# A change to a kernel

A Trainium2 kernel in raw Bass. Each change is traced through the code before it is run; then its result is given, and at the end why.

## The inputs

From the reference program:

~~~python
kernel_name = 'mk_xattn_ffn_d4_seqx_r8_39cdc7'
~~~

The reference program's inputs, by name, type and shape:

~~~text
x: float32 [8, 256, 128]
ctx_2048: float32 [8, 256, 256]
mask_BxS2_if0: int32 [8, 256]
mask_BxS2_fk1: float32 [8, 256]
L0_xattn_Wq: float32 [128, 1024]
L0_xattn_Wkv: float32 [256, 2048]
L0_xattn_null_kv: float32 [2, 64]
L0_xattn_Wout: float32 [1024, 128]
L0_xattn_ln_scale: float32 [128]
L0_xattn_ln_bias: float32 [128]
L0_ffn_W_r: float32 [128, 128]
L0_ffn_W_k: float32 [128, 128]
L0_ffn_W_v: float32 [128, 128]
L0_ffn_mu_r: float32 [128]
L0_ffn_mu_k: float32 [128]
L1_xattn_W_in: float32 [128, 128]
L1_xattn_b_in: float32 [128]
L1_xattn_g_res: float32 [128]
L1_xattn_g_init: float32 [256]
L1_ffn_weight: float32 [128, 128]
L1_ffn_aux_weight1: float32 [128, 128]
L1_ffn_aux_weight2: float32 [128, 128]
L1_ffn_bias: float32 [128]
L2_xattn_w_qkv: float32 [384, 128]
L2_xattn_w_proj: float32 [128, 128]
L2_xattn_b_proj: float32 [128]
L2_ffn_router_w: float32 [8, 128]
L2_ffn_w1_w: float32 [8, 512, 128]
L2_ffn_w1_b: float32 [8, 512]
L2_ffn_w2_w: float32 [8, 128, 512]
L2_ffn_w2_b: float32 [8, 128]
L2_ffn_wg_w: float32 [8, 512, 128]
L2_ffn_wg_b: float32 [8, 512]
L3_xattn_W_src: float32 [256, 256]
L3_xattn_b_src: float32 [256]
L3_xattn_W_tgt: float32 [128, 128]
L3_xattn_b_tgt: float32 [128]
L3_xattn_W_out: float32 [128, 256]
L3_xattn_b_out: float32 [128]
L3_ffn_router_w: float32 [128, 8]
L3_ffn_router_b: float32 [8]
L3_ffn_sw1: float32 [128, 256]
L3_ffn_sb1: float32 [256]
L3_ffn_sw2: float32 [256, 128]
L3_ffn_sb2: float32 [128]
L3_ffn_rw1: float32 [8, 128, 256]
L3_ffn_rb1: float32 [8, 256]
L3_ffn_rw2: float32 [8, 256, 128]
L3_ffn_rb2: float32 [8, 128]
~~~

## The kernel

This version passes the check below. Parts that the changes do not touch are left out, as marked.

~~~python
from contextlib import ExitStack
import numpy as np
import concourse.bass as bass
from concourse import mybir
F32 = mybir.dt.float32
F32R = mybir.dt.float32r
BF16 = mybir.dt.bfloat16
I32 = mybir.dt.int32
ALU = mybir.AluOpType
ACT = mybir.ActivationFunctionType
AX = mybir.AxisListType
P = 128
B, T, D = 8, 256, 128
CTX = 256
PAIRS = B // 2
TT = T // P
NT = 2 * TT
N = 2 * T
EPS = 1e-5
EPS_OUT = 1e-6
GH = 4
RING = 3
H0, D0 = 16, 64
H2, D2 = 16, 8
H3, D3 = 8, 16
NE = 8
# ... lines 27 to 30 left out
E3 = NE + 1
NEG = -1.0e30
SLOT2, SLOT3 = 32, 64
MASKROW = 48
MROW = P - 1
class Attn:
# ... lines 37 to 43 stand in the diff
A2 = Attn("L2", H2 // GH, 2, float(D2) ** -0.5, MROW)
A3 = Attn("L3", H3 // GH, 1, float(D3) ** -0.5, MROW)
def order(a):
    for q in range(2):
        yield "project", 0, q
        yield "take", 0, q
# ... lines 50 to 61 left out
    for u in range(a.groups):
        near, far = u + 1 < a.groups, u + 2 < a.groups
        for step in STEPS_OF[a.name].split():
# ... lines 65 to 74 left out
            elif kind == "tail":
                if late and late[0][0] == "tail":
                    yield late.pop(0)
            elif kind in ("scores", "turn"):
                if near:
                    yield kind, u + 1, n
            elif far:
# ... lines 82 to 88 stand in the diff
          "values0 tail0 exp3 split1",
}
EARLY = [("wq0", H0 * D0), ("ident", P), ("wk0", 2 * H0 * D0), ("wv0", 2 * H0 * D0),
         ("tri", 2 * T), ("decay", 2 * T), ("iota", T), ("srow", 2), ("nkcol", 1), ("esum", 4 * 32),
         ("nullv", H0 // 2 * P), ("wout0", H0 // 2 * D), ("sel0", H0 // 2 * P), ("wcT", D),
         ("a1", D), ("a2", D)]
# ... lines 95 to 103 left out
def signals():
    s = {}
    s.update(w_early=0, w_late=0, rows=0, pl=0, pre_dve=0, pre_pe=0, pre_act=0, pre_pool=0)
    s.update(x_in=16, ctx_in=64)
    s.update(stored=16, x_out=1)
    s.update(dve=0, pool=0)
    s.update(mv=8, rs=8, xn=8 * NT, tr=8, xT=8)
    s.update(p_ss=1, p_rp=1, p_hp=1, p_eq=1, p_bd=1, p_bds=1, p_pb=1, p_g=1, p_dep=1, p_deps=1,
             p_pd=1, p_pds=1)
# ... lines 113 to 117 left out
    s.update(L0act=2 * 2 * A0.groups, L0qkr=2 * A0.groups, L0v=8, L0ve=8, L0o=A0.groups, L0oe=A0.groups,
             L0nul=2, L0pn=2, L0rr=2, L0r=8, L0rm=8, L0y=2, L0ys=2, L0yr=2, L0yx=2, L0init=1, xlb=1)
    s.update(f_a=1, f_r=1, f_k=1, f_rp=1, f_kp=1, f_th=1, f_kr=1, f_ka=1, f_v=1)
    s.update(L1w=1, L1y=1, L1fy=1, L1fb=1, L1ft=1)
    s.update(L2bp=2 * A2.groups, L2k=A2.groups, L2q=GH * A2.groups, L2v=1, L2ve=4, L2ext=1,
             L2init=1, L2xb=1)
    s.update(L3tm=2 * A3.groups, L3bp=2 * A3.groups,
             L3k=2 * A3.groups, L3q=GH * A3.groups, L3v=1, L3vt=1, L3ve=1, L3mask=1, L3xb=1)
# ... lines 126 to 131 left out
    s.update(g_zg=ne2, g_z1=ne2, g_gl=ne2, g_h=ne2, g_y=ne2, g_ty=NE, g_acc=NE)
    s.update(h_z=ne3, h_h=ne3, h_y=ne3, h_ty=E3, h_acc=E3)
    s.update(w_in0=64, w_in1=64, sb2x=1)
    return s
def program(nc, t, steps):
    sig = signals()
    sig.update(dve=steps[0], pool=steps[1])
    made = {}
    with ExitStack() as ctx:
        def sb(name, shape, dt=F32, where=None):
            return (where or ctx).enter_context(nc.sbuf_tensor(name + "_sb", shape, dt))
        S = {n: ctx.enter_context(nc.semaphore(n + "_sem")) for n in sig}
# ... lines 144 to 147 left out
        xb = sb("xb", [P, NT, D])
        xn = sb("xn", [P, NT, D])
        xnT = sb("xnT", [P, N])
        ctxT = sb("ctxT", [P, 2, 2, T])
# ... lines 152 to 154 left out
        pdb = sb("pdb", [P, NT, D])
        st6 = sb("st6", [P, NT, 6])
        mv = sb("mv", [P, NT, 2])
        rs = sb("rs", [P, NT])
# ... lines 159 to 165 left out
        wn0 = sb("wn0", [P, P])
        nvw = sb("nvw", [P, D])
        wc = sb("wc", [P, D])
        nm = sb("nm", [P, 2, TT, GH])
        nmS = sb("nmS", [P, 2, TT, P])
# ... lines 171 to 173 left out
        tmp = sb("tmp", [P, N])
# ... lines 175 to 188 left out
        pn = sb("pn", [P, T])
        rr = sb("rr", [P, T])
# ... lines 191 to 193 left out
        with region() as part:
            qk0 = sb("qk0", [P, RING, GH, 2, T + 2], F32, part)
            qkr0 = sb("qkr0", [P, 2, 2, 2, T + 2], F32R, part)
            v0 = sb("v0", [P, 2, TT, H0 * D0], F32, part)
            with region() as early:
                eqb = sb("eqb", [P, 2, TT, T], BF16, early)
                bds = sb("bds", [P, NT, P], BF16, early)
            oT0 = sb("oT0", [P, H0 // 2, T], F32, part)
# ... lines 202 to 217 left out
        gsel = hb[:, 0:2, :].rearrange("p s (b t) -> p s b t", b=2)
        dep = gl[:, 1, :].rearrange("p (n d) -> p n d", n=NT)
# ... lines 220 to 225 left out
        bank = [ctx.enter_context(nc.psum_tensor(f"bank{i}", [P, 512], F32)) for i in range(8)]
        SB_, TB, OB, PJ, PX = bank[0:2], bank[2:4], bank[4:6], bank[6], bank[7]
# ... lines 228 to 241 left out
        def four(ap):
            return ap.rearrange("p (n d) -> p n d", n=NT)
# ... lines 244 to 250 left out
        def _(sp):
            def load_pair(i, first):
                sp.dma_start(xin[:, :, :], t["x"][i].rearrange("p (n d) -> p n d", n=NT)).then_inc(S["x_in"], 16)
                sp.dma_start(ctxT[:, :, :, :], t["ctxT"][i].rearrange("p (k b j) -> p k b j", k=2, b=2)).then_inc(S["ctx_in"], 16)
                sp.dma_start(ctxN[:, :, :], t["ctxN"][i].rearrange("p (n d) -> p n d", n=NT)).then_inc(S["ctx_in"], 16)
                sp.dma_start(maskB[:, :], t["maskrow"][i].broadcast_to([P, N])).then_inc(S["ctx_in"], 16)
                sp.dma_start(maskC[:, :], t["maskcol"][i]).then_inc(S["ctx_in"], 16)
# ... lines 258 to 260 left out
            for n, c in ROWS:
                sp.dma_start(r[n][:, :], t["row_" + n].broadcast_to([P, c])).then_inc(S["rows"], 16)
# ... lines 263 to 265 left out
            with sp.Fori(0, PAIRS) as it:
# ... lines 267 to 269 left out
                def rows_of_maxima(a):
                    for u in range(a.groups):
                        sp.wait_ge(S[a.name + "mte"], at_cut(a.name + "mte", u + 1))
                        dst, src = stack_row(a, u)
                        sp.dma_start(dst, src).then_inc(S[a.name + "mrow"], 16)
# ... lines 275 to 291 left out
                sp.dma_start(t["out"][it].rearrange("p (n d) -> p n d", n=NT), xb[:, :, :]).then_inc(S["stored"], 16)
            sp.wait_ge(S["stored"], 16 * (PAIRS + 1))
            sp.wait_ge(S["x_in"], 16 * (PAIRS + 1))
            sp.wait_ge(S["ctx_in"], 64 * (PAIRS + 1))
        @block.tensor
        def _(pe):
            mm = nc.tensor.matmul
            ident = w["ident"]
            pe.wait_ge(S["w_early"], 16 * len(EARLY))
            pe.wait_ge(S["pre_dve"], 1)
            for p in range(2):
                for q in range(2):
                    m = mm(bank[0][:, p * B:(p + 1) * B], w["tri"][:, q * T + p * P:q * T + (p + 1) * P],
                           plf[:, q, :], start=(p == 0 and q == 0), stop=(q == 1), skip_group_check=True)
            m.then_inc(S["pre_pe"], 1)
            for q in range(H0 // 2):
                m = mm(bank[1][:, 0:D], w["nullv"][:, q * P:(q + 1) * P], w["wout0"][:, q * D:(q + 1) * D],
                       start=(q == 0), stop=(q == H0 // 2 - 1))
            m.then_inc(S["pre_pe"], 1)
            mm(bank[2][:, 0:D], w["a1"][:, :], w["wcT"][:, :], start=True, stop=True).then_inc(S["pre_pe"], 1)
            pe.wait_ge(S["pre_act"], 1)
            mm(bank[3][:, 0:D], wcomb[:, :], w["a2"][:, :], start=True, stop=True).then_inc(S["pre_pe"], 1)
            with pe.Fori(0, PAIRS) as it:
                regs = turn(pe, it)
                def at(name, n=None):
                    return count(pe, regs, name, n)
                def norm_transposes(part):
                    for n in range(NT):
                        pe.wait_ge(S["xn"], at("xn", NT * part + n + 1))
                        m = pe.transpose(PX[:, n * P:(n + 1) * P], xn[:, n, :], ident[:, :])
                    m.then_inc(S["tr"], 1)
                def depool_1():
                    pe.wait_ge(S["p_eq"], at("p_eq"))
                    for b in range(2):
                        for q in range(TT):
                            for p in range(2):
                                m = mm(SB_[0][:, (b * TT + q) * P:(b * TT + q + 1) * P],
                                       eqb[:, b, p, q * P:(q + 1) * P], oneb[:, :],
                                       start=(b == q == p == 0), stop=(p == 1), skip_group_check=True)
                    m.then_inc(S["p_bd"], 1)
                    pe.wait_ge(S["p_hp"], at("p_hp"))
# ... lines 333 to 339 stand in the diff
                def depool_2():
                    pe.wait_ge(S["p_bds"], at("p_bds"))
                    for b in range(2):
                        for q in range(TT):
                            m = mm(SB_[1][:, b * T:(b + 1) * T], bds[:, b * TT + q, :], trib[:, q, :],
                                   start=(b == q == 0), stop=(q == 1), skip_group_check=True)
                    m.then_inc(S["p_pb"], 1)
                def depool_3():
                    pe.wait_ge(S["p_g"], at("p_g"))
                    pe.wait_ge(S["p_deps"], at("p_deps"))
# ... lines 350 to 356 stand in the diff
                def project0(u, q):
                    b, pair = u // A0.gpb, 2 * (u % A0.gpb) + q
                    cols = slice(pair * P, (pair + 1) * P)
                    n = 2 * u + q
                    if n:
                        pe.wait_ge(S["L0act"], at("L0act", 2 * n))
                        pe.wait_ge(S["L0qkr"], at("L0qkr", n))
                    mm(PJ[:, 0:T], w["wq0"][:, cols], xnT[:, b * T:(b + 1) * T], start=True, stop=True)
# ... lines 365 to 390 left out
                def scores(a, u, c):
                    for i in range(TT):
# ... lines 393 to 395 left out
                        dst = SB_[n % 2]
# ... lines 397 to 416 left out
                def turn_maxima(a, u):
# ... lines 418 to 420 left out
                    if a is A0 and u == a.gpb + 2:
                        pe.wait_ge(S["L0yx"], at("L0yx", 1))
                    for i in range(TT):
                        src = nmS[:, u // a.gpb, i, u % a.gpb:P:32] if a is A0 else nm[:, u % 2, i, :]
                        m = pe.transpose(PX[0:GH, i * P:(i + 1) * P], src, ident[:, :])
                    m.then_inc(S[a.name + "mt"], 1)
                def scores_T(a, u, h, c):
# ... lines 428 to 432 left out
                    dst = TB[n % 2]
# ... lines 434 to 443 left out
                def values(a, u, h):
# ... lines 445 to 447 left out
                    if a is A0:
                        if u:
                            pe.wait_ge(S["L0oe"], at("L0oe", u))
# ... lines 451 to 459 left out
                        if b and g == 0:
                            pe.wait_ge(S["L0rm"], at("L0rm", 4))
# ... lines 462 to 466 left out
                        m.then_inc(S["L0pv"], 1)
# ... lines 468 to 472 left out
                    s, first = g // of_set, g % of_set == 0
                    for j in range(2):
                        for c in range(GH):
                            m = mm(OB[0][32 * c:32 * c + 32, s * T:(s + 1) * T], vv[:, b, 2 * h + j, GH * g + c, :],
                                   pbuf[:, buf, c, j * T:(j + 1) * T], start=(first and h == j == 0),
# ... lines 478 to 507 stand in the diff
                        pe.wait_ge(S[n + "oe"], at(n + "oe", b + 1))
                        if b:
                            pe.wait_ge(S[n + "yx"], at(n + "yx", b))
                        for i in range(TT):
                            for s in range(2):
                                m = pe.transpose(OB[1][:, (2 * i + s) * P:(2 * i + s + 1) * P],
                                                 oe[:, s * T + i * P:s * T + (i + 1) * P], ident[:, :])
                        m.then_inc(S[n + "tn"], 1)
                    elif phase == 1:
# ... lines 517 to 520 left out
                    else:
                        pe.wait_ge(S[n + "ont"], at(n + "ont", b + 1))
                        wo = w["wp2"] if a is A2 else w["wo3"]
                        for i in range(TT):
                            dst = OB[1][:, i * P:(i + 1) * P]
# ... lines 526 to 532 left out
                def attention(a, project, before, tail):
                    for step, u, n in order(a):
                        if step == "project":
                            project(u, n)
                        elif step == "scores":
                            scores(a, u, n)
                        elif step == "before":
                            before()
                        elif step == "turn":
                            turn_maxima(a, u)
                        elif step == "exp":
                            scores_T(a, u, n // GH, n % GH)
                        elif step == "values":
# ... lines 546 to 565 stand in the diff
                               start=(n == 0), stop=True, skip_group_check=True)
                    m.then_inc(S["L2v"], 1)
                    pe.wait_ge(S["L2ve"], at("L2ve", 4))
                    pe.wait_ge(S["L2ext"], at("L2ext"))
                def values3():
                    for n in range(NT):
                        for k in range(2):
                            m = mm(TB[0][:, n * P:(n + 1) * P], ctxT[:, k, n // TT, (n % TT) * P:(n % TT + 1) * P],
                                   w["wv3"][:, k * D:(k + 1) * D], start=(n == k == 0), stop=(k == 1),
                                   skip_group_check=True)
                    m.then_inc(S["L3v"], 1)
                    pe.wait_ge(S["L3ve"], at("L3ve"))
                def tokens_by(lhs, wgt, dst, name):
                    for n in range(NT):
                        m = mm(dst[:, n * P:(n + 1) * P], lhs[:, n * P:(n + 1) * P], wgt, start=(n == 0), stop=True,
                               skip_group_check=True)
                    m.then_inc(S[name], 1)
                def route(part, n, rt_):
                    pe.wait_ge(S["xT"], at("xT", part + 1))
                    for k in range(NT):
                        m = mm(PJ[:, k * NE:(k + 1) * NE], xnT[:, k * P:(k + 1) * P], rt_[:, :], start=(k == 0),
                               stop=True, skip_group_check=True)
                    m.then_inc(S[n + "lg"], 1)
                def gate_bias(n, b2):
                    pe.wait_ge(S[n + "gate"], at(n + "gate"))
                    for k in range(NT):
                        m = pe.transpose(PX[0:NE, k * P:(k + 1) * P], gates[:, k, :], ident[:, :])
                    m.then_inc(S[n + "gt"], 1)
                    pe.wait_ge(S[n + "gts"], at(n + "gts"))
                    for k in range(NT):
# ... lines 596 to 609 stand in the diff
                mm(TB[0][:, :], w["wk"][:, :], xk, start=True, stop=True).then_inc(S["f_kp"], 1)
                pe.wait_ge(S["f_r"], at("f_r"))
                tokens_by(xr, w["wr"][:, :], SB_[0], "f_rp")
                pe.wait_ge(S["f_ka"], at("f_ka"))
                tokens_by(ka, w["wv"][:, :], SB_[1], "f_v")
# ... lines 615 to 617 left out
                tokens_by(xnT, win[:, :], SB_[0], "L1y")
# ... lines 619 to 627 left out
                def expert_out2(n):
# ... lines 629 to 632 left out
                    for k in range(NT):
                        m = mm(OB[e % 2][:, k * P:(k + 1) * P], hb[:, n % 3, k * P:(k + 1) * P],
                               stream[:, e % 2, 2, f * P:(f + 1) * P], start=(f == 0 and k == 0), stop=(f == FT2 - 1),
                               skip_group_check=True)
# ... lines 637 to 660 left out
                def expert_out3(n):
# ... lines 662 to 665 left out
                    for k in range(NT):
                        m = mm(OB[e % 2][:, k * P:(k + 1) * P], hb[:, n % 3, k * P:(k + 1) * P],
                               w["fw2"][:, n * D:(n + 1) * D], start=(f == 0 and k == 0), stop=(f == FT3 - 1),
                               skip_group_check=True)
# ... lines 670 to 681 left out
        def _(act):
            f = nc.scalar.activation
            act.wait_ge(S["pre_pe"], 3)
            f(wcomb[:, :], bank[2][:, 0:D], ACT.Copy).then_inc(S["pre_act"], 1)
            with act.Fori(0, PAIRS) as it:
                regs = turn(act, it)
                def at(name, n=None):
                    return count(act, regs, name, n)
                def norm_out(part):
                    act.wait_ge(S["tr"], at("tr", part + 1))
                    f(xnT[:, :], PX[:, :], ACT.Copy).then_inc(S["xT"], 1)
                def turned(a, u):
# ... lines 694 to 696 left out
                    f((mT if a is A0 else mTr)[:, :], PX[0:GH, 0:T], ACT.Copy).then_inc(S[a.name + "mte"], 1)
                def exps(a, u, n):
# ... lines 699 to 703 left out
                    f(pbuf[:, j % 2, n % GH, :], TB[k % 2][:, :], ACT.Exp, scale=a.scale).then_inc(S[a.name + "p"], 1)
                def take0(u, q):
                    n = 2 * u + q
                    act.wait_ge(S["L0proj"], at("L0proj", n + 1))
                    if u >= RING:
                        act.wait_ge(S["L0st"], at("L0st", A0.items * (u - RING + 1)))
# ... lines 710 to 713 left out
                def take2(u, q):
# ... lines 715 to 719 left out
                    if q == 0:
                        f(bpart[0][:, 0:T], PJ[:, 0:T], ACT.Copy, scale=gb[:, 0:1]).then_inc(S["L2bp"], 1)
# ... lines 722 to 734 left out
                def attention(a, take, before, tail):
                    for step, u, n in order(a):
                        if step == "take":
                            take(u, n)
                        elif step == "before":
                            before()
                        elif step == "turn":
                            turned(a, u)
                        elif step == "exp":
# ... lines 744 to 756 stand in the diff
                        for k in range(2):
                            dst = v2[:, b, 2:4, :, 9 * k:9 * k + D2].rearrange("p j (s k c) d -> p j s k c d", s=2, k=2)[:, :, :, k]
                            src = TB[0][:, b * T:(b + 1) * T].rearrange("p (j s k c d) -> p j s k c d", j=2, s=2, k=2, c=4)[:, :, :, k]
# ... lines 760 to 765 stand in the diff
                    f(pn[:, :], PX[:, 0:T], ACT.Exp, scale=A0.scale).then_inc(S["L0pn"], 1)
                def tail(a):
                    n = a.name
                    def run(b, phase):
                        if phase == 0:
                            act.wait_ge(S[n + "pv"], at(n + "pv", a.halves * a.gpb * (b + 1)))
                            f(oe, OB[0][:, :], ACT.Copy).then_inc(S[n + "oe"], 1)
                        if phase == 1:
                            act.wait_ge(S[n + "tb"], at(n + "tb", b + 1))
                            f(ont, four(OB[1][:, :]), ACT.Copy).then_inc(S[n + "ont"], 1)
                    return run
                act.wait_ge(S["ctx_in"], at("ctx_in"))
                for n, unused in enumerate((xnT[:, 0:CTX], xnT[:, CTX:2 * CTX], pn[:, :], rr[:, :])):
# ... lines 779 to 788 stand in the diff
                act.wait_ge(S["f_rp"], at("f_rp"))
                f(tmp[:, :], SB_[0][:, :], ACT.Tanh, scale=0.5).then_inc(S["f_th"], 1)
                norm_out(2)
                norm_out(3)
                act.wait_ge(S["L1fb"], at("L1fb"))
                f(tmp2[:, :], tmp[:, :], ACT.Tanh).then_inc(S["L1ft"], 1)
                norm_out(4)
                attention(A2, take2, v2_out, tail(A2))
# ... lines 797 to 800 left out
                def gates_out(n):
                    act.wait_ge(S[n + "gt"], at(n + "gt"))
                    f(gT[:, :], PX[0:NE, :], ACT.Copy).then_inc(S[n + "gts"], 1)
                route("L2")
                for n in range(NE * FT2):
# ... lines 806 to 808 left out
                    f(gl[:, n % 2, :], SB_[n % 2][:, :], ACT.Gelu, bias=w["bg2"][:, n:n + 1]).then_inc(S["g_gl"], 1)
# ... lines 810 to 815 left out
                for n in range(E3 * FT3):
# ... lines 817 to 819 left out
                    f(hb[:, n % 3, :], SB_[n % 2][:, :], ACT.Gelu, bias=w["fb1"][:, n:n + 1]).then_inc(S["h_h"], 1)
# ... lines 821 to 823 left out
        def _(dve):
# ... lines 825 to 836 left out
            v.tensor_tensor(wnt[:, :, :], w["wq0"][:, :].rearrange("p (h d) -> p h d", h=H0),
                            r["nk"][:, None, :].broadcast_to([P, H0, D0]), ALU.mult).then_inc(pre, 1)
# ... lines 839 to 849 left out
            v.tensor_scalar(cum[:, 1, :, :], cum[:, 0, :, :], float(T), None, ALU.add).then_inc(pre, 1)
# ... lines 851 to 855 left out
            with dve.Fori(0, PAIRS) as it:
# ... lines 857 to 859 left out
                def at(name, n=None):
                    return count(dve, regs, name, n)
                def mark(ins):
                    made["dve"] += 1
                    ins.then_inc(S["dve"], 1)
                    return made["dve"]
                def after(k):
                    dve.wait_ge(S["dve"], at_cut("dve", k))
                def link(ins):
                    after(mark(ins))
                def norm(part, src):
# ... lines 871 to 875 left out
                    m.then_inc(S["mv"], 1)
                    dve.wait_ge(S["rs"], at("rs", part + 1))
                    for n in range(NT):
                        v.tensor_scalar(xn[:, n, :], src[:, n, :], mv[:, n, 0:1], rs[:, n:n + 1], ALU.subtract,
                                        ALU.mult).then_inc(S["xn"], 1)
                    dve.wait_ge(S["xn"], at_cut("xn", NT * (part + 1)))
                def maxima(a, u, c):
                    for i in range(TT):
                        n = 8 * u + TT * c + i
                        dve.wait_ge(S[a.name + "score"], at(a.name + "score", n + 1))
                        if a is A0:
                            dst = nmS[:, u // a.gpb, i, 32 * c + u % a.gpb:32 * c + u % a.gpb + 1]
                            width = T + 2
                        else:
                            if u >= 2 and c == i == 0:
                                dve.wait_ge(S[a.name + "mt"], at(a.name + "mt", u - 1))
                            dst = nm[:, u % 2, i, c:c + 1]
# ... lines 893 to 895 left out
                def round0(u, q):
# ... lines 897 to 904 left out
                def q_low(q_, c, rows, x_, scale, high, signal):
                    v.scalar_tensor_tensor(q_[rows, c, :], x_[rows, 0:T], scale[rows, :], high[rows, 0:T].bitcast(F32),
                                           ALU.mult, ALU.add).then_inc(S[signal], 1)
                def split2(u, q):
# ... lines 909 to 915 left out
                    else:
                        v.scalar_tensor_tensor(k2[:, u % RING, :], PJ[:, :], gb[:, 3:4], bpart[1][:, :].bitcast(F32),
                                               ALU.mult, ALU.add).then_inc(S["L2k"], 1)
                def mask3(u, q):
# ... lines 920 to 927 left out
                    v.scalar_tensor_tensor(masked[:, T:2 * T], PJ[:, T:2 * T], w["bk3"][:, s:s + 1], mqk[:, b, 1, :],
                                           ALU.add, ALU.mult).then_inc(S["L3tm"], 1)
# ... lines 930 to 942 left out
                def attention(a, take, split, before, out, tail):
                    for step, u, n in order(a):
                        if step == "take":
                            take(u, n)
                        elif step == "split":
                            split(u, n)
                        elif step == "scores":
                            maxima(a, u, n)
                        elif step == "before":
                            before()
                        elif step == "values":
# ... lines 954 to 965 stand in the diff
                        dve.wait_ge(S["L0y"], at("L0y", 1))
                    g = u % A0.gpb
# ... lines 968 to 1002 stand in the diff
                        dve.wait_ge(S[n + "y"], at(n + "y", b + 1))
                        if b == 0:
                            dve.wait_ge(S[n + "xb"], at(n + "xb"))
                        xs = x[:, b * TT:(b + 1) * TT, :]
                        m = v.tensor_tensor(xs, OB[1][:, 0:T].rearrange("p (i d) -> p i d", i=TT),
                                            xb[:, b * TT:(b + 1) * TT, :], ALU.add)
                        m.then_inc(S[n + "yx"], 1)
                    def run(b, phase):
# ... lines 1011 to 1016 left out
                        if a is A2:
# ... lines 1018 to 1021 left out
                            v.tensor_tensor(o, px, rc.broadcast_to([P, 16, 2, D2 + 1]), ALU.mult).then_inc(S[n + "on"], 1)
                        else:
# ... lines 1024 to 1027 left out
                            v.tensor_tensor(o, px, rc.broadcast_to([P, 16, D3 + 1]), ALU.mult).then_inc(S[n + "on"], 1)
                    return run
                def v3_out():
                    dve.wait_ge(S["L3v"], at("L3v"))
                    v.tensor_tensor(gl[:, 0, :].rearrange("p (n d) -> p n d", n=NT), four(TB[0][:, :]),
                                    r["bv3"][:, None, :].broadcast_to([P, NT, D]), ALU.add).then_inc(S["L3vt"], 1)
                    dve.wait_ge(S["ctx_in"], at("ctx_in"))
# ... lines 1035 to 1044 left out
                for n in range(NT):
                    k = mark(v.tensor_scalar(eqb[:, n // 2, n % 2, :], w["iota"][:, :], cc[:, 0, n:n + 1], None, ALU.is_equal))
                after(k)
                for n in range(NT):
                    m = v.scalar_tensor_tensor(eqb[:, n // 2, n % 2, :], w["iota"][:, :], cc[:, 1, n:n + 1],
                                               eqb[:, n // 2, n % 2, :], ALU.is_equal, ALU.add)
                m.then_inc(S["p_eq"], 1)
                dve.wait_ge(S["p_rp"], at("p_rp"))
                for n in range(NT):
# ... lines 1054 to 1072 stand in the diff
                mu = w["mu"]
                v.scalar_tensor_tensor(xk, xnT[:, :], mu[:, 1:2], hb[:, 1, :], ALU.mult, ALU.add).then_inc(S["f_k"], 1)
                v.scalar_tensor_tensor(xr, xnT[:, :], mu[:, 0:1], hb[:, 0, :], ALU.mult, ALU.add).then_inc(S["f_r"], 1)
                dve.wait_ge(S["f_v"], at("f_v"))
                dve.wait_ge(S["f_th"], at("f_th"))
                link(v.scalar_tensor_tensor(four(hb[:, 0, :]), four(tmp[:, :]), 1.0, four(SB_[1][:, :]), ALU.add, ALU.mult))
                link(v.scalar_tensor_tensor(x[:, :, :], four(hb[:, 0, :]), 0.5, x[:, :, :], ALU.mult, ALU.add))
                v.tensor_scalar(win[:, :], w["win"][:, :], w["gres"][:, 0:1], None, ALU.mult).then_inc(S["L1w"], 1)
# ... lines 1081 to 1094 left out
                def route(n, bias):
                    dve.wait_ge(S[n + "lg"], at(n + "lg"))
                    src = PJ[:, 0:NT * NE].rearrange("p (n e) -> p n e", n=NT)
# ... lines 1098 to 1119 left out
                def weigh(n, e, bank_, sem_y, y_n, sem_ty, sem_acc, gated=True):
# ... lines 1121 to 1123 left out
                    dst = (tmp, tmp2)[e % 2]
# ... lines 1125 to 1130 left out
                for n in range(NE * FT2):
# ... lines 1132 to 1135 left out
                    v.scalar_tensor_tensor(hb[:, n % 3, :], TB[n % 2][:, :], w["b12"][:, n:n + 1], gl[:, n % 2, :],
                                           ALU.add, ALU.mult).then_inc(S["g_h"], 1)
                    if n == 2:
                        dve.wait_ge(S["L2bias"], at("L2bias"))
                        v.tensor_tensor(x[:, :, :], four(PJ[:, :]), x[:, :, :], ALU.add).then_inc(S["L2acc0"], 1)
# ... lines 1141 to 1151 left out
                for n in range(E3 * FT3):
                    if n == 2:
                        dve.wait_ge(S["L3bias"], at("L3bias"))
                        dve.wait_ge(S["sb2x"], at("sb2x"))
                        v.tensor_tensor(x[:, :, :], four(PJ[:, :]), xb[:, :, :], ALU.add).then_inc(S["L3acc0"], 1)
# ... lines 1157 to 1161 left out
        def _(pool):
# ... lines 1163 to 1166 left out
            def pads0(behind):
# ... lines 1168 to 1173 left out
                g.memset(qk0[D0:D0 + 1, :, :, 1, :], 1.0).then_inc(S["L0init"], 1)
            pool.wait_ge(S["w_early"], 16 * len(EARLY))
            pool.wait_ge(S["rows"], 16 * len(ROWS))
            pool.wait_ge(S["pre_dve"], 9)
# ... lines 1178 to 1184 left out
            with pool.Fori(0, PAIRS) as it:
                regs = turn(pool, it)
                def at(name, n=None):
                    return count(pool, regs, name, n, cut=True)
                def link(ins):
                    made["pool"] += 1
                    ins.then_inc(S["pool"], 1)
                    pool.wait_ge(S["pool"], at("pool", made["pool"]))
                def inv_std(src, dst, scale, eps, signal, k=1):
                    n = dst.shape[1]
                    link(g.tensor_scalar(rt[:, 0:n], src, scale, eps, ALU.mult, ALU.add))
                    g.tensor_tensor(dst, rt[:, 0:n], half[:, 0:n], ALU.pow).then_inc(S[signal], 1)
                    pool.wait_ge(S[signal], at(signal, k))
                def norm(part, scale=1.0, eps=EPS):
                    pool.wait_ge(S["mv"], at("mv", part + 1))
                    inv_std(mv[:, :, 1], rs[:, :], scale, eps, "rs", part + 1)
                def tail0(b):
                    pool.wait_ge(S["L0ys"], at("L0ys", b + 1))
# ... lines 1203 to 1208 left out
                g.tensor_tensor(xb[:, :, :], xin[:, :, :], bcast(r["lb0"]), ALU.add).then_inc(S["xlb"], 1)
                tail0(0)
                tail0(1)
                pool.wait_ge(S["L0y"], at("L0y"))
# ... lines 1213 to 1231 left out
                g.tensor_tensor(ka, tmp2[:, :], tmp2[:, :], ALU.mult).then_inc(S["f_ka"], 1)
# ... lines 1233 to 1235 left out
                g.tensor_tensor(xb[:, :, :], x[:, :, :], bcast(r["bp2"]), ALU.add).then_inc(S["L2xb"], 1)
                pool.wait_ge(S["L2init"], at("L2init"))
                for b in range(2):
                    for j in range(TT):
                        for k in range(2):
                            dst = v2[:, b, j, :, 9 * k:9 * k + D2].rearrange("p (s k c) d -> p s k c d", s=2, k=2)
                            src = ctxN[:, 2 * b + j, D:2 * D].rearrange("p (s k c d) -> p s k c d", s=2, k=2, c=GH)
# ... lines 1243 to 1246 left out
                for e in range(NE):
# ... lines 1248 to 1250 left out
                    g.tensor_tensor(x[:, :, :], x[:, :, :], four((tmp, tmp2)[e % 2][:, :]), ALU.add).then_inc(S["g_acc"], 1)
                norm(6)
                g.tensor_tensor(xb[:, :, :], x[:, :, :], bcast(r["bo3"]), ALU.add).then_inc(S["L3xb"], 1)
                pool.wait_ge(S["ctx_in"], at("ctx_in"))
# ... lines 1255 to 1270 left out
                for e in range(E3):
# ... lines 1272 to 1274 left out
                    dst = x
                    if e == E3 - 1:
                        dst = xb
# ... lines 1278 to 1347 left out
        at = 32 * cc + 9 * (u % 2)
# ... lines 1349 to 1386 left out
        at = 32 * (h % GH)
# ... lines 1388 to 1426 left out
~~~

## The check

Each version is built for the chip and then run in the instruction-level simulator with its race detector on. The run must end, and the outputs must be finite and agree with the reference within bounds. A version can fail by a data race, a semaphore race, a deadlock, NaN or inf, wrong values, a read of memory that it has not written, or a refusal by the build. The simulator fills memory that was never written with NaN and refuses most reads of bytes that still belong to an earlier tile. The race detector takes semaphore waits and drains, with what follows from them, as order. Queue order serves between TensorE's matmuls and transposes, except in the row-tile case below; on another engine it does not order a compute instruction's write after an earlier compute instruction's read, whatever the distance. It also counts as data races, when nothing orders them, two engines on one PSUM bank and 32-partition quadrant, reads included; two matmuls from different row tiles of one tiling mode into one bank and quadrant; and two Pool instructions in which different Q7 cores both read or both write the same 16 partitions, the cores being counted from each operand's start partition. A wait on an engine's compute instruction covers its earlier compute instructions. Most reads of SBUF or PSUM bytes last written under another tensor's name are refused, padding included.

## Change 1, to the kernel above

~~~diff
--- before.py
+++ after.py
@@ -37,7 +37,7 @@
     def __init__(self, name, groups_of_batch, halves, scale, srow):
         self.name, self.gpb, self.halves, self.scale, self.srow = name, groups_of_batch, halves, scale, srow
         self.groups = 2 * groups_of_batch
-        self.phases = 1 if name == "L0" else 3
+        self.phases = 4 if name == "L0" else 3
         self.items = GH * halves
         self.keys = 2 * P * halves
 A0 = Attn("L0", H0 // GH, 1, float(D0) ** -0.5, D0)
@@ -82,7 +82,7 @@
                 yield kind, u + 2, n
     yield from late
 STEPS_OF = {
-    "L0": "scores0 exp0 scores1 exp1 scores2 scores3 project0 take0 exp2 project1 take1 turn0 values0 tail0 exp3",
+    "L0": "scores0 exp0 scores1 tail0 exp1 scores2 scores3 project0 take0 tail0 exp2 project1 take1 tail0 turn0 values0 tail0 exp3",
     "L2": "scores0 exp0 scores1 project0 take0 exp1 values0 tail0 split0 exp2 tail0 scores2 exp3 tail0 scores3 project1 take1 "
           "exp4 exp5 values0 turn0 exp6 split1 exp7",
     "L3": "scores0 exp0 scores1 project0 take0 scores2 exp1 scores3 tail0 split0 project1 take1 turn0 exp2 tail0 "
@@ -333,7 +333,7 @@
                     for b in range(2):
                         for s in range(TT):
                             for q in range(s + 1):
-                                m = mm(TB[0][:, (b * TT + s) * P:(b * TT + s + 1) * P],
+                                m = mm(OB[0][:, (b * TT + s) * P:(b * TT + s + 1) * P],
                                        w["decay"][:, q * T + s * P:q * T + (s + 1) * P], hps[:, b * TT + q, :],
                                        start=(b == s == q == 0), stop=(q == s), skip_group_check=True)
                     m.then_inc(S["p_dep"], 1)
@@ -350,7 +350,7 @@
                     for b in range(2):
                         for q in range(TT):
                             for s in range(TT):
-                                m = mm(TB[1][:, (b * TT + q) * P:(b * TT + q + 1) * P],
+                                m = mm(OB[1][:, (b * TT + q) * P:(b * TT + q + 1) * P],
                                        gsel[:, s, b, q * P:(q + 1) * P], dep[:, b * TT + s, :],
                                        start=(b == q == s == 0), stop=(s == 1), skip_group_check=True)
                     m.then_inc(S["p_pd"], 1)
@@ -478,30 +478,35 @@
                                    stop=(g % of_set == of_set - 1 and h == a.halves - 1 and j == 1),
                                    skip_group_check=True)
                     m.then_inc(S[a.name + "pv"], 1)
-                def finish0(b):
-                    pe.wait_ge(S["L0mte"], at("L0mte", A0.gpb * (b + 1) if b else A0.gpb + 2))
-                    mm(PX[:, 0:T], wn0[:, :], xnT[:, b * T:(b + 1) * T], start=True, stop=False, skip_group_check=True)
-                    for i in range(TT):
-                        m = mm(PX[:, i * P:(i + 1) * P], nmS[:, b, i, :], ident[:, :], start=False, stop=(i == 1),
-                               skip_group_check=True)
-                    m.then_inc(S["L0nul"], 1)
-                    pe.wait_ge(S["L0rr"], at("L0rr", b + 1))
-                    for q in range(4):
-                        dst = PX if q % 2 == 0 else OB[1]
-                        if q >= 2:
-                            pe.wait_ge(S["L0rm"], at("L0rm", 4 * b + q - 1))
-                        for k in range(2):
-                            m = mm(dst[:, k * T:(k + 1) * T], w["sel0"][:, (2 * q + k) * P:(2 * q + k + 1) * P],
-                                   rr[:, :], start=(k == 0), stop=(k == 1), skip_group_check=True)
-                        m.then_inc(S["L0r"], 1)
-                    pe.wait_ge(S["L0rm"], at("L0rm", 4 * b + 4))
-                    for i in range(TT):
-                        for q in range(H0 // 2):
-                            mm(PX[:, i * P:(i + 1) * P], oT0[:, q, i * P:(i + 1) * P], w["wout0"][:, q * D:(q + 1) * D],
-                               start=(i == q == 0), stop=False, skip_group_check=True)
-                        m = mm(PX[:, i * P:(i + 1) * P], pn[:, i * P:(i + 1) * P], nvw[:, :], start=False, stop=True,
-                               skip_group_check=True)
-                    m.then_inc(S["L0y"], 1)
+                def finish0(b, phase):
+                    if phase == 0:
+                        pe.wait_ge(S["L0mte"], at("L0mte", A0.gpb * (b + 1) if b else A0.gpb + 2))
+                        mm(PX[:, 0:T], wn0[:, :], xnT[:, b * T:(b + 1) * T], start=True, stop=False,
+                           skip_group_check=True)
+                        for i in range(TT):
+                            m = mm(PX[:, i * P:(i + 1) * P], nmS[:, b, i, :], ident[:, :], start=False, stop=(i == 1),
+                                   skip_group_check=True)
+                        m.then_inc(S["L0nul"], 1)
+                    elif phase == 1:
+                        pe.wait_ge(S["L0rr"], at("L0rr", b + 1))
+                        for q in range(4):
+                            dst = PX if q % 2 == 0 else OB[1]
+                            if q >= 2:
+                                pe.wait_ge(S["L0rm"], at("L0rm", 4 * b + q - 1))
+                            for k in range(2):
+                                m = mm(dst[:, k * T:(k + 1) * T], w["sel0"][:, (2 * q + k) * P:(2 * q + k + 1) * P],
+                                       rr[:, :], start=(k == 0), stop=(k == 1), skip_group_check=True)
+                            m.then_inc(S["L0r"], 1)
+                    elif phase == 2:
+                        pe.wait_ge(S["L0rm"], at("L0rm", 4 * b + 4))
+                        for i in range(TT):
+                            dst = PX[:, i * P:(i + 1) * P]
+                            for q in range(H0 // 2):
+                                mm(dst, oT0[:, q, i * P:(i + 1) * P], w["wout0"][:, q * D:(q + 1) * D],
+                                   start=(i == q == 0), stop=False, skip_group_check=True)
+                            m = mm(dst, pn[:, i * P:(i + 1) * P], nvw[:, :], start=False, stop=True,
+                                   skip_group_check=True)
+                        m.then_inc(S["L0y"], 1)
                 def finish(a, b, phase):
                     n = a.name
                     if phase == 0:
@@ -546,20 +551,27 @@
                             values(a, u, n)
                         elif step == "tail":
                             tail(u, n)
-                def values0():
-                    n = 0
-                    for b in range(2):
-                        for j in range(TT):
-                            for f in range(2):
-                                if n >= 2:
-                                    pe.wait_ge(S["L0ve"], at("L0ve", n - 1))
-                                for k in range(2):
-                                    m = mm(TB[n % 2][:, :], ctxT[:, k, b, j * P:(j + 1) * P],
-                                           w["wv0"][:, k * H0 * D0 + f * 512:k * H0 * D0 + (f + 1) * 512],
-                                           start=(k == 0), stop=(k == 1))
-                                m.then_inc(S["L0v"], 1)
-                                n += 1
+                def value0(n):
+                    b, j, f = n // 4, n // 2 % 2, n % 2
+                    if n >= 2:
+                        pe.wait_ge(S["L0ve"], at("L0ve", n - 1))
+                    for k in range(2):
+                        m = mm(TB[n % 2][:, :], ctxT[:, k, b, j * P:(j + 1) * P],
+                               w["wv0"][:, k * H0 * D0 + f * 512:k * H0 * D0 + (f + 1) * 512],
+                               start=(k == 0), stop=(k == 1))
+                    m.then_inc(S["L0v"], 1)
+                def before0():
+                    depool_1()
+                    value0(2)
+                    value0(3)
+                    depool_2()
+                    value0(4)
+                    value0(5)
+                    depool_3()
+                    value0(6)
+                    value0(7)
                     pe.wait_ge(S["L0ve"], at("L0ve", 8))
+                    pe.wait_ge(S["p_pds"], at("p_pds"))
                 def values2():
                     for n in range(NT):
                         m = mm(TB[0][:, n * P:(n + 1) * P], xnT[:, n * P:(n + 1) * P], w["wv2"][:, :],
@@ -596,14 +608,13 @@
                         m = mm(PJ[:, k * P:(k + 1) * P], gT[:, k * P:(k + 1) * P], b2, start=(k == 0), stop=True,
                                skip_group_check=True)
                     m.then_inc(S[n + "bias"], 1)
-                depool_1()
+                pe.wait_ge(S["ctx_in"], at("ctx_in"))
+                value0(0)
+                value0(1)
                 norm_transposes(0)
-                depool_2()
                 pe.wait_ge(S["xT"], at("xT", 1))
                 pe.wait_ge(S["L0init"], at("L0init"))
-                depool_3()
-                pe.wait_ge(S["p_pds"], at("p_pds"))
-                attention(A0, project0, values0, lambda b, phase: finish0(b))
+                attention(A0, project0, before0, finish0)
                 norm_transposes(1)
                 pe.wait_ge(S["w_late"], 16 * len(LATE))
                 pe.wait_ge(S["f_k"], at("f_k"))
@@ -744,13 +755,17 @@
                             exps(a, u, n)
                         elif step == "tail":
                             tail(u, n)
-                def v0_out():
-                    for n in range(0, 8, 2):
-                        act.wait_ge(S["L0v"], at("L0v", n + 1))
-                        b, j, h = n // 4, n // 2 % 2, n % 2
-                        if n:
-                            act.wait_ge(S["L0ve"], at("L0ve", n))
-                        f(v0[:, b, j, h * 512:(h + 1) * 512], TB[n % 2][:, :], ACT.Copy).then_inc(S["L0ve"], 1)
+                def value0_out(n):
+                    act.wait_ge(S["L0v"], at("L0v", n + 1))
+                    b, j, h = n // 4, n // 2 % 2, n % 2
+                    if n:
+                        act.wait_ge(S["L0ve"], at("L0ve", n))
+                    f(v0[:, b, j, h * 512:(h + 1) * 512], TB[n % 2][:, :], ACT.Copy).then_inc(S["L0ve"], 1)
+                def before0():
+                    act.wait_ge(S["p_dep"], at("p_dep"))
+                    f(dep, four(OB[0][:, :]), ACT.Copy).then_inc(S["p_deps"], 1)
+                    for n in (2, 4, 6):
+                        value0_out(n)
                 def v2_out():
                     act.wait_ge(S["L2v"], at("L2v"))
                     for b in range(2):
@@ -760,6 +775,8 @@
                             f(dst.rearrange("p j s c d -> p (j s) c d"), src.rearrange("p j s c d -> p (j s) c d"),
                               ACT.Copy).then_inc(S["L2ve"], 1)
                 def tail0(b, phase):
+                    if phase:
+                        return
                     act.wait_ge(S["L0nul"], at("L0nul", b + 1))
                     if b:
                         act.wait_ge(S["L0y"], at("L0y", b))
@@ -779,10 +796,9 @@
                     m = f(unused, ctxN[:, n, :], ACT.Square, accum_out=ss[:, n:n + 1])
                 m.then_inc(S["p_ss"], 1)
                 act.wait_ge(S["p_ss"], at("p_ss"))
+                value0_out(0)
                 norm_out(0)
-                act.wait_ge(S["p_dep"], at("p_dep"))
-                f(dep, four(TB[0][:, :]), ACT.Copy).then_inc(S["p_deps"], 1)
-                attention(A0, take0, v0_out, tail0)
+                attention(A0, take0, before0, tail0)
                 norm_out(1)
                 act.wait_ge(S["f_kp"], at("f_kp"))
                 f(tmp2[:, :], TB[0][:, :], ACT.Relu).then_inc(S["f_kr"], 1)
@@ -954,12 +970,26 @@
                             out(u)
                         elif step == "tail":
                             tail(u, n)
-                def v0_out():
-                    for n in range(1, 8, 2):
-                        dve.wait_ge(S["L0v"], at("L0v", n + 1))
-                        dve.wait_ge(S["L0ve"], at("L0ve", n))
-                        b, j, h = n // 4, n // 2 % 2, n % 2
-                        v.tensor_copy(v0[:, b, j, h * 512:(h + 1) * 512], TB[n % 2][:, :]).then_inc(S["L0ve"], 1)
+                def value0_out(n):
+                    dve.wait_ge(S["L0v"], at("L0v", n + 1))
+                    dve.wait_ge(S["L0ve"], at("L0ve", n))
+                    b, j, h = n // 4, n // 2 % 2, n % 2
+                    v.tensor_copy(v0[:, b, j, h * 512:(h + 1) * 512], TB[n % 2][:, :]).then_inc(S["L0ve"], 1)
+                def before0():
+                    dve.wait_ge(S["p_bd"], at("p_bd"))
+                    v.tensor_scalar(bds[:, :, :], four(SB_[0][:, :]), 1.0, None, ALU.min).then_inc(S["p_bds"], 1)
+                    value0_out(3)
+                    dve.wait_ge(S["p_pb"], at("p_pb"))
+                    link(v.tensor_scalar(tmp[:, :], SB_[1][:, :], -1.0, 0.0, ALU.add, ALU.max))
+                    for s in range(TT):
+                        m = v.tensor_scalar(gsel[:, s, :, :], tmp[:, :].rearrange("p (b t) -> p b t", b=2),
+                                            float(T - 1), w["srow"][:, s:s + 1], ALU.min, ALU.is_equal)
+                    m.then_inc(S["p_g"], 1)
+                    value0_out(5)
+                    dve.wait_ge(S["p_pd"], at("p_pd"))
+                    v.tensor_tensor(pdb[:, :, :], four(OB[1][:, :]), r["bin"][:, None, :].broadcast_to([P, NT, D]),
+                                    ALU.add).then_inc(S["p_pds"], 1)
+                    value0_out(7)
                 def out0(u):
                     dve.wait_ge(S["L0o"], at("L0o", u + 1))
                     if u == A0.gpb:
@@ -968,35 +998,39 @@
                     v.tensor_copy(oT0[:, 2 * g:2 * g + 2, :], OB[0][:, :].rearrange("p (k t) -> p k t", k=2))\
                         .then_inc(S["L0oe"], 1)
                 def tail0(b, phase):
-                    dve.wait_ge(S["L0pn"], at("L0pn", b + 1))
-                    dve.wait_ge(S["L0pv"], at("L0pv", A0.gpb * (b + 1)))
-                    if b:
-                        dve.wait_ge(S["L0r"], at("L0r", 4 * b))
-                    link(v.tensor_tensor(rr[:, :], OB[1][:, 0:T], pn[:, :], ALU.add))
-                    link(v.reciprocal(rr[:, :], rr[:, :]))
-                    v.tensor_tensor(pn[:, :], pn[:, :], rr[:, :], ALU.mult).then_inc(S["L0rr"], 1)
-                    dve.wait_ge(S["L0oe"], at("L0oe", A0.gpb * (b + 1)))
-                    for q in range(4):
-                        dve.wait_ge(S["L0r"], at("L0r", 4 * b + q + 1))
-                        src = PX if q % 2 == 0 else OB[1]
-                        o = oT0[:, 2 * q:2 * q + 2, :]
-                        v.tensor_tensor(o, src[:, :].rearrange("p (k t) -> p k t", k=2), o, ALU.mult)\
-                            .then_inc(S["L0rm"], 1)
-                    dve.wait_ge(S["L0y"], at("L0y", b + 1))
-                    for i in range(TT):
-                        k = mark(v.bn_stats(st6[:, i, :], PX[:, i * P:(i + 1) * P]))
-                    after(k)
-                    for i in range(TT):
-                        m = v.bn_aggr(mv[:, i, :], st6[:, i, :])
-                    m.then_inc(S["L0ys"], 1)
-                    dve.wait_ge(S["L0yr"], at("L0yr", b + 1))
-                    for i in range(TT):
-                        xt = x[:, b * TT + i, :]
-                        link(v.tensor_scalar(xt, PX[:, i * P:(i + 1) * P], mv[:, i, 0:1], rs[:, i:i + 1], ALU.subtract,
-                                             ALU.mult))
-                        link(v.tensor_tensor(xt, xt, r["ls0"][:, :], ALU.mult))
-                        m = v.tensor_tensor(xt, xt, xb[:, b * TT + i, :], ALU.add)
-                    m.then_inc(S["L0yx"], 1)
+                    if phase == 0:
+                        dve.wait_ge(S["L0pn"], at("L0pn", b + 1))
+                        dve.wait_ge(S["L0pv"], at("L0pv", A0.gpb * (b + 1)))
+                        if b:
+                            dve.wait_ge(S["L0r"], at("L0r", 4 * b))
+                        link(v.tensor_tensor(rr[:, :], OB[1][:, 0:T], pn[:, :], ALU.add))
+                        link(v.reciprocal(rr[:, :], rr[:, :]))
+                        v.tensor_tensor(pn[:, :], pn[:, :], rr[:, :], ALU.mult).then_inc(S["L0rr"], 1)
+                    elif phase == 1:
+                        dve.wait_ge(S["L0oe"], at("L0oe", A0.gpb * (b + 1)))
+                        for q in range(4):
+                            dve.wait_ge(S["L0r"], at("L0r", 4 * b + q + 1))
+                            src = PX if q % 2 == 0 else OB[1]
+                            o = oT0[:, 2 * q:2 * q + 2, :]
+                            v.tensor_tensor(o, src[:, :].rearrange("p (k t) -> p k t", k=2), o, ALU.mult)\
+                                .then_inc(S["L0rm"], 1)
+                    elif phase == 2:
+                        dve.wait_ge(S["L0y"], at("L0y", b + 1))
+                        for i in range(TT):
+                            k = mark(v.bn_stats(st6[:, i, :], PX[:, i * P:(i + 1) * P]))
+                        after(k)
+                        for i in range(TT):
+                            m = v.bn_aggr(mv[:, i, :], st6[:, i, :])
+                        m.then_inc(S["L0ys"], 1)
+                    else:
+                        dve.wait_ge(S["L0yr"], at("L0yr", b + 1))
+                        for i in range(TT):
+                            xt = x[:, b * TT + i, :]
+                            link(v.tensor_scalar(xt, PX[:, i * P:(i + 1) * P], mv[:, i, 0:1], rs[:, i:i + 1],
+                                                 ALU.subtract, ALU.mult))
+                            link(v.tensor_tensor(xt, xt, r["ls0"][:, :], ALU.mult))
+                            m = v.tensor_tensor(xt, xt, xb[:, b * TT + i, :], ALU.add)
+                        m.then_inc(S["L0yx"], 1)
                 def tail(a):
                     n = a.name
                     def output(b):
@@ -1054,19 +1088,9 @@
                     m = v.scalar_tensor_tensor(hps[:, n, :], ctxN[:, n, 0:D], ss[:, n:n + 1], r["ginit"][:, :],
                                                ALU.mult, ALU.mult)
                 m.then_inc(S["p_hp"], 1)
-                dve.wait_ge(S["p_bd"], at("p_bd"))
-                v.tensor_scalar(bds[:, :, :], four(SB_[0][:, :]), 1.0, None, ALU.min).then_inc(S["p_bds"], 1)
-                dve.wait_ge(S["p_pb"], at("p_pb"))
-                link(v.tensor_scalar(tmp[:, :], SB_[1][:, :], -1.0, 0.0, ALU.add, ALU.max))
-                for s in range(TT):
-                    m = v.tensor_scalar(gsel[:, s, :, :], tmp[:, :].rearrange("p (b t) -> p b t", b=2), float(T - 1),
-                                        w["srow"][:, s:s + 1], ALU.min, ALU.is_equal)
-                m.then_inc(S["p_g"], 1)
-                dve.wait_ge(S["p_pd"], at("p_pd"))
-                v.tensor_tensor(pdb[:, :, :], four(TB[1][:, :]), r["bin"][:, None, :].broadcast_to([P, NT, D]), ALU.add)\
-                    .then_inc(S["p_pds"], 1)
+                value0_out(1)
                 dve.wait_ge(S["xlb"], at("xlb"))
-                attention(A0, round0, lambda u, q: None, v0_out, out0, tail0)
+                attention(A0, round0, lambda u, q: None, before0, out0, tail0)
                 dve.wait_ge(S["L0yx"], at("L0yx"))
                 norm(1, x)
                 dve.wait_ge(S["f_a"], at("f_a"))
~~~

### Trace

**Step 1. Hunks in order.**
- `Attn`: L0 `phases` goes 1 to 4.
- `STEPS_OF["L0"]`: three more `tail0` slots.
- `depool_1`: second product moves TB[0] to OB[0]. `depool_3`: TB[1] to OB[1].
- PE `finish0`: split in phases 0, 1, 2 (PX, OB[1]; L0nul, L0r, L0y).
- PE `values0` becomes `value0(n)`, mixed with the depool parts in `before0` (TB, SB_, OB; L0v, L0ve, p_*).
- PE loop start: waits `ctx_in`, then `value0(0)`, `value0(1)`, then the transposes. The depool calls move into `before0`.
- ACT: `value0_out`, `before0` (dep from OB[0]), `tail0` returns for phase > 0, and `value0_out(0)` runs before `norm_out(0)`.
- DVE: `value0_out`, `before0` (bds, tmp, gsel, pdb), `tail0` in four phases, and `value0_out(1)` before the `xlb` wait.

**Step 2. Do the four phases fit the slots?** A0.gpb is 4, groups 8. The body that fills `late` is left out. `finish0(0, 0)` waits L0mte 6, so it must come after turn 5, which the u=4 trip issues. The slot after `values0` at u=4 therefore takes phase 0. At u=5 the slots after `scores1`, `take0` and `take1` take phases 1, 2, 3. Turn 6 follows and waits `L0yx` 1, which DVE phase 3 gives two slots earlier. For b=1 `yield from late` gives the rest in order. The printed waits are compatible with this; the hidden queue contents are not asserted.

**Step 3. Does a phase wait for something behind it?** Phase 0: PE L0nul, then ACT `L0pn`, then DVE `L0rr`. Phase 1: PE waits L0rr 1, produces L0r 1 and 2, and waits L0rm 1 before q=2; DVE phase 1 gives L0rm 1 after L0r 1. Phase 2: PE waits L0rm 4, DVE waits L0y 1, Pool answers L0ys with L0yr for DVE phase 3. Between the phases PE runs `project0(7, 0)`, n=14, waiting `L0qkr` 14, which belongs to the previous unit's take. No cycle appears there.

**Step 4. PX and OB[1] across the split.** PX holds y from phase 2 to phase 3. The only other writer of PX in the loop of groups is `turn_maxima`, and u=6 waits `L0yx`. OB[1] is rewritten by batch 1's values only after `pe.wait_ge(S["L0rm"], at("L0rm", 4))`. That closes both.

**Step 5. Counts in `before0`.** PE `value0(2)` waits L0ve 1, `value0(3)` waits 2, given by ACT item 0 and DVE item 1. `depool_2` waits p_bds, which DVE gives before `value0_out(3)`. `value0(4)` waits 3 (ACT item 2, after dep), and `value0(5)` waits 4 (DVE item 3). `depool_3` waits p_g and p_deps, both already reachable. `value0(6)` waits 5, `value0(7)` waits 6 (DVE item 5 after p_g). DVE then waits p_pd and finishes with item 7, so L0ve reaches 8. The order 0..7 is strict, since each eviction waits the previous count. No deadlock.

**Step 6. OB banks at a new trip.** The last expert is e=8, in OB[0]; its consumer `weigh` is on DVE. `depool_1` waits `p_eq` of the new trip, a later DVE instruction, so it covers that read. OB[1] follows the same wait. Closed.

**Step 7. SB_ banks in `before0`.** `depool_1` now writes SB_[0] inside attention. Could scores of unit 0 have been issued before the `before` step, with DVE maxima still reading SB_[0]? `p_eq` and `p_hp` are older DVE marks and would not cover such a read. The position of `before` in `order` is left out, so this stays open and carries no verdict.

**Step 8. TB banks at the loop start.** The banks are `SB_, TB, OB, PJ, PX = bank[0:2], bank[2:4], ...`, so TB[0] is bank[2] and TB[1] is bank[3]. The PE prelude, printed whole, ends with:

`mm(bank[2][:, 0:D], w["a1"]...)` giving pre_pe 3, then `pe.wait_ge(S["pre_act"], 1)`, then `mm(bank[3][:, 0:D], wcomb[:, :], w["a2"]...)` giving pre_pe 4.

For bank[2]: ACT waits pre_pe 3, copies it to `wcomb` and increments pre_act. PE has waited for that. `value0(0)` into TB[0] is safe on the first trip.

For bank[3]: who reads the product? The ACT prelude is printed whole and takes only bank[2]. Pool cannot touch PSUM, nor can DMA, as the Trainium skill's PSUM page states. The combined weight `wc` is a separate [P, D] buffer, so the reader is a DVE evacuation in the partly omitted prelude (lines 839 to 855). The exact line is unseen, but no other engine can evacuate the product.

**Step 9. Is that DVE read ordered before the new write?** Formerly PE's first acts in the trip were `depool_1`, with `pe.wait_ge(S["p_eq"], at("p_eq"))`; p_eq comes from DVE inside its loop, after its prelude, so it covered the bank[3] read before any TB write. Now PE executes:

`pe.wait_ge(S["ctx_in"], at("ctx_in"))`, `value0(0)`, `value0(1)`.

For n=1, `if n >= 2` is false, so no L0ve wait exists. `value0(1)` writes `TB[n % 2]` = bank[3], all 512 columns and 128 partitions, `start=(k == 0)`. The wait just before it is on `ctx_in`, raised by the four context DMAs in `load_pair`. None of those printed DMAs reads anything DVE makes. `turn(pe, it)` sets registers. PE's earlier wait `pre_dve` 1 is the first prelude mark, before pre_pe 4 exists.

So the evacuation follows pre_pe 4, and `value0(1)` follows it only in PE's queue. The path from the DVE read to the PE write is empty. This needs no special timing for a happens-before detector. The Trainium skill's PSUM page also gives a collision for two engines on one bank and quadrant. If PE were far enough ahead, `wc` would take values of v0 as well, but the race is met first.

**Step 10. Later trips.** TB's last users at the end of a trip are the L3 exps, read by ACT and waited by PE through its values. The second trip's TB write looks ordered. The defect is of the first trip only.

**Step 11. SBUF of moved reads.** eqb and bds share space with `oT0`, which is first written by `out0`, after `before0`. gsel and dep live in hb and gl; whether these overlay v0 or qk0 is in omitted lines. Left open.

**Step 12. Weighing.** The semaphore counts and phases hold. The bank[3] overwrite by `value0(1)` on the first trip lost the `p_eq` wait that ordered it after the prelude's DVE read, and no printed wait replaces it. The possible SB_[0] conflict would be the same kind. The remaining doubt is an unseen order through SP before the first context load. The forecast is a data race on PSUM.

Verdict before the run: it fails with a data race (chance of passing: 17 in 100).

### Result

The version failed with a data race.

~~~text
PsumBankConflict: PSUM bank conflict (core 0): DVE READ(bank3) and the earlier PE WRITE(bank3) both use PSUM bank 3, partitions 0-31, and nothing orders them: the earlier instruction is PE instruction #18 and engine DVE is only synchronized with PE instructions through #14.
Prior Instruction I-340 :  PE Matmult out=[dt.float32@bank3_set:[[512, 128], [1, 512]]] in=[dt.float32@wv0_sb_set+1536:[[2048, 128], [1, 512]], dt.float32@ctxT_sb_set+512:[[1024, 128], [1, 128]]] start_tensor_calc=False stop_tensor_calc=True tile_size=(128, 128) tile_position=(0, 0)  update:S[L0v_sem]++1
Current Instruction I-4131 : DVE TensorCopy wait:S[pre_pe_sem]>=4 out=[dt.float32@wc_sb_set:[[128, 128], [1, 128]]] in=[dt.float32@bank3_set:[[512, 128], [1, 128]]]  update:S[pre_dve_sem]++1
~~~

## Trying a fix

Steps 8 and 9 found this fault. PE #18, writing `wv0` times `ctxT` to `bank3`, is `value0(1)`; the DVE TensorCopy into `wc`, gated by `pre_pe` 4, is the prelude read. DVE knows PE through #14 only. PE must wait for a DVE instruction after that copy; `xn` 1 also orders earlier Pool work.

~~~diff
--- before.py
+++ after.py
@@ -610,4 +610,5 @@
                     m.then_inc(S[n + "bias"], 1)
                 pe.wait_ge(S["ctx_in"], at("ctx_in"))
+                pe.wait_ge(S["xn"], at("xn", 1))
                 value0(0)
                 value0(1)
~~~

The first `xn` of a trip is a DVE instruction behind the whole prelude, so both TB writes follow the read of bank 3. DVE's `norm` waits for Pool's `rs`, which brings Pool's earlier work too. No count changes, and `norm(0)` very likely stands before `value0_out(1)`, so no cycle is expected. Two open risks remain: scores before `before0` could clash with `depool_1` on SB_[0], and `v0` could share bytes with depool buffers. A pass is more likely than not. Chance of passing: 74 in 100.

The patched version passed the check.

The run confirms that the race on bank 3 is gone and that neither risk of the forecast came up; the patched version was not run on a chip. The patch cures the fault but adds more order than needed: the `xn` wait holds in every trip and also before `value0(0)`, which gives up the overlap of the first two products with the part of DVE's `norm(0)` up to its first `xn`. "PE must wait for a DVE instruction after that copy" is too strict: waiting for the copy itself would do. That `norm(0)` stands first was a guess at left-out lines; the pass bears it out, since behind `value0_out(1)`, which waits for `L0v` 2, its `xn` would have closed a cycle with the new wait.

## Why change 1 failed

The rule is that queue order on PE does not order its write after another engine's read of a PSUM bank; a wait that reaches that read does. It is the check's rule. Before the change the `p_eq` wait in `depool_1` gave that order, since it came from DVE's loop body, behind the prelude.

On a chip, the Trainium skill's PSUM page has two engines on one bank and quadrant collide: overlap means wrong data and an error, and an earlier write gives `wc` values of v0 (not run).

The trace in hindsight. The forecast was right. Steps 8 and 9 decided it, and they hold: the reader, whose line was left out of the print, was inferred by excluding the other engines, and the message confirms it.

One detail is false: step 2 says that DVE phase 3 gives `L0yx` 1 two slots before turn 6, but in `take1 tail0 turn0` that phase is the step directly before the turn. The order, and so the verdict, is unaffected. Step 2 also leaned on the unseen queue of `late`, steps 7 and 11 on omitted lines, and step 10 says only "looks ordered".

The pass of the patched version settles for the check the doubts of steps 2 and 7: the phases fit, and the possible SB_[0] conflict was no second fault. For steps 10 and 11 it shows less, because its `xn` wait adds order in every trip. The race message itself shows that no order through SP stood in for the lost wait.

To carry over. When work that writes a PSUM bank is moved to the front of a loop, check which wait now orders it after the prelude's last read of that bank on another engine; guards such as `if n >= 2` leave the first uses bare.
